# A change to a kernel

A Trainium2 kernel in Tile for eight cores. Each change is traced through the code before it is run; then its result is given, and at the end why.

## The inputs

From the reference program:

~~~python
kernel_name = 'mk_hybrid_d1_jaxref_r8_8713a9'
~~~

The reference program's inputs, by name, type and shape, before any split over the cores:

~~~text
L0_attn_a_x: bfloat16 [8, 256, 128]
L0_attn_a_Wq: bfloat16 [128, 128]
L0_attn_a_bq: bfloat16 [128]
L0_attn_a_Wk: bfloat16 [128, 128]
L0_attn_a_bk: bfloat16 [128]
L0_attn_a_Wv: bfloat16 [128, 128]
L0_attn_a_bv: bfloat16 [128]
L0_attn_a_Wo: bfloat16 [128, 128]
L0_attn_a_bo: bfloat16 [128]
L0_attn_b_W_K: bfloat16 [16, 64, 128]
L0_attn_b_W_Q: bfloat16 [16, 64, 128]
L0_attn_b_W_V: bfloat16 [16, 64, 128]
L0_attn_b_W_O: bfloat16 [128, 1024]
L0_ffn_centroids: bfloat16 [8, 128]
L0_ffn_ln_g: bfloat16 [8, 128]
L0_ffn_ln_b: bfloat16 [8, 128]
L0_ffn_w1: bfloat16 [8, 512, 128]
L0_ffn_b1: bfloat16 [8, 512]
L0_ffn_w2: bfloat16 [8, 128, 512]
L0_ffn_b2: bfloat16 [8, 128]
~~~

## The kernel

This version passes the check below.

~~~python
import contextlib
import math
import concourse.bass as bass
import concourse.tile as tile
from concourse import mybir
from concourse.masks import make_identity
BF = mybir.dt.bfloat16
F32 = mybir.dt.float32
U32 = mybir.dt.uint32
ALU = mybir.AluOpType
AF = mybir.ActivationFunctionType
AX = mybir.AxisListType
ET = mybir.EngineType
EPS = 1e-5
OFFS = [0, 1, 2, 4, 8, 16, 32, 64, 128]
CADD = 0.125
def input_shard_spec():
    return {"L0_attn_a_x": (("core_a", "core_b", "hbm"), None, None)}
def kernel(tc, ins, outs):
    nc = tc.nc
    I = {k.replace("L0_", ""): v[:] for k, v in ins.items()}
    with contextlib.ExitStack() as st:
        cp = st.enter_context(tc.sbuf_pool(name="cp", bufs=1))
        wp = st.enter_context(tc.sbuf_pool(name="wp", bufs=2))
        pp = st.enter_context(tc.psum_pool(name="pp", bufs=1))
        def big(name):
            return pp.tile([128, 512], F32, name=name, tag="big", bufs=5)
        def accp(name):
            return pp.tile([128, 512], F32, name=name, tag="acc", bufs=2)
        def tpp(name):
            return pp.tile([128, 512], F32, name=name, tag="tp", bufs=1)
        x0 = cp.tile([128, 2, 128], BF, name="x0")
        wa = cp.tile([128, 4, 128], BF, name="wa")
        rows = cp.tile([27, 128], BF, name="rows")
        b1r = cp.tile([128, 512], BF, name="b1r")
        wk = cp.tile([128, 4, 256], BF, name="wk")
        wq = cp.tile([128, 4, 256], BF, name="wq")
        won = cp.tile([128, 1024], BF, name="won")
        bo = cp.tile([1, 128], BF, name="bo")
        b2 = cp.tile([8, 128], BF, name="b2")
        idn = cp.tile([128, 128], BF, name="idn")
        nc.vector.memset(b1r[:], 0.0)
        nc.scalar.preload_act_table_set("natural_log_exp_and_others")
        nc.sync.dma_start(out=x0[:], in_=I["attn_a_x"][0].rearrange("(p c) d -> p c d", c=2))
        nc.scalar.dma_start(out=wa[:, 1, :], in_=I["attn_a_Wk"])
        nc.sync.dma_start(out=wa[:, 0, :], in_=I["attn_a_Wq"])
        nc.scalar.dma_start(out=wa[:, 2, :], in_=I["attn_a_Wv"])
        make_identity(nc, idn[:])
        for i, k in enumerate(["bq", "bk", "bv"]):
            nc.gpsimd.dma_start(out=rows[24 + i : 25 + i, :], in_=I["attn_a_" + k].unsqueeze(0))
        nc.gpsimd.dma_start(out=wq[:], in_=I["attn_b_W_Q"].rearrange("(j g) (p l) d -> (g p) j (l d)", g=4, l=2))
        nc.sync.dma_start(out=rows[0:8, :], in_=I["ffn_ln_g"])
        nc.sync.dma_start(out=rows[8:16, :], in_=I["ffn_ln_b"])
        nc.sync.dma_start(out=rows[16:24, :], in_=I["ffn_centroids"])
        nc.sync.dma_start(out=wk[:], in_=I["attn_b_W_K"].rearrange("(j g) (p l) d -> (g p) j (l d)", g=4, l=2))
        nc.sync.dma_start(out=wa[:, 3, :], in_=I["attn_a_Wo"])
        nc.sync.dma_start(out=b1r[0:8, :], in_=I["ffn_b1"])
        w1T = cp.tile([128, 8, 512], BF, name="w1T")
        for hf in range(2):
            nc.sync.dma_start_transpose(
                out=w1T[:, 4 * hf : 4 * hf + 4].rearrange("d e f -> d (e f)"),
                in_=I["ffn_w1"].rearrange("e f d -> (e f) d")[2048 * hf : 2048 * hf + 2048],
            )
        nc.sync.dma_start(out=bo[:], in_=I["attn_a_bo"].unsqueeze(0))
        nc.sync.dma_start(out=b2[:], in_=I["ffn_b2"])
        nc.sync.dma_start(out=won[:], in_=I["attn_b_W_O"])
        w2T = cp.tile([128, 4, 8, 128], BF, name="w2T")
        for c in range(4):
            nc.sync.dma_start_transpose(
                out=w2T[:, c].rearrange("f e d -> f (e d)"),
                in_=I["ffn_w2"].rearrange("e d f -> (e d) f")[:, c * 128 : (c + 1) * 128],
            )
        wvT = cp.tile([128, 1024], BF, name="wvT")
        nc.sync.dma_start_transpose(out=wvT[:], in_=I["attn_b_W_V"].rearrange("i h d -> (i h) d"))
        woT = cp.tile([128, 8, 128], BF, name="woT")
        idf = cp.tile([128, 128], F32, name="idf")
        sel = cp.tile([128, 8, 16, 8], BF, name="sel")
        bones = cp.tile([128, 16], BF, name="bones")
        ones1 = cp.tile([1, 128], BF, name="ones1")
        iota8 = cp.tile([128, 8], F32, name="iota8")
        kpad = cp.tile([128, 384], BF, name="kpad")
        vpad = cp.tile([128, 384], BF, name="vpad")
        vaug = cp.tile([128, 2, 16, 66], BF, name="vaug")
        wz = cp.tile([128, 512], BF, name="wz")
        cadd = cp.tile([128, 1], F32, name="cadd")
        eb = cp.tile([128, 8, 128], BF, name="eb")
        ex = cp.tile([128, 2, 10, 16], F32, name="ex")
        vec = cp.tile([128, 27], F32, name="vec")
        qv = cp.tile([128, 8], F32, name="qv")
        G = cp.tile([128, 8, 128], BF, name="G")
        waT = cp.tile([128, 4, 128], BF, name="waT")
        w1s = cp.tile([128, 8, 4, 128], BF, name="w1s")
        aT = cp.tile([128, 16, 128], BF, name="aT")
        gT = vec[:, 0:8]
        bT = vec[:, 8:16]
        centT = vec[:, 16:24]
        vqkv = vec[:, 24:27]
        def warm(n, pool=tpp, N=512):
            if n:
                pw = pool("pwarm")
                for _ in range(n):
                    nc.tensor.matmul(pw[:, 0:N], lhsT=wz[:, 0:128], rhs=wz[:, 0:N], start=True, stop=True)
        st.enter_context(tc.manual_schedule(engines={ET.PE, ET.Pool, ET.DVE, ET.Activation}))
        nc.vector.memset(wz[:], 0.0)
        nc.vector.memset(kpad[:, 0:128], 0.0)
        nc.vector.memset(vpad[:, 0:128], 0.0)
        nc.vector.memset(ones1[:], 1.0)
        nc.vector.memset(cadd[:], CADD)
        for e in range(8):
            nc.vector.memset(iota8[:, e : e + 1], float(e))
        nc.vector.tensor_copy(idf[:], idn[:])
        with nc.allow_low_precision("0/1 sums"):
            nc.vector.tensor_reduce(bones[:], idn[:].rearrange("p (h d) -> p h d", d=8), axis=AX.X, op=ALU.add)
        nc.gpsimd.memset(ex[:, :, 9, :], 256.0 - 9.0)
        nc.gpsimd.memset(vaug[:, :, :, 64:66], 1.0)
        nc.gpsimd.tensor_scalar(
            eb[:],
            idn[:, 0:8].unsqueeze(2).to_broadcast([128, 8, 128]),
            1.0 / (128 * CADD),
            1.0,
            op0=ALU.mult,
            op1=ALU.mult,
        )
        def stats(srcs, nm):
            s6 = wp.tile([128, 2, 6], F32, name="s6" + nm, tag="s6")
            mv = wp.tile([128, 2, 2], F32, name="mv" + nm, tag="mv")
            for c in range(2):
                nc.vector.bn_stats(s6[:, c, :], srcs[c])
            for c in range(2):
                nc.vector.bn_aggr(mv[:, c, :], s6[:, c, :])
            return mv
        def rsq(dst, src):
            nc.scalar.activation(dst, src, AF.Ln)
            nc.scalar.activation(dst, dst, AF.Exp, scale=-0.5)
        def norm(dst, srcs, mv, r):
            for c in range(2):
                nc.vector.tensor_scalar(
                    dst[:, c, :], srcs[c], mv[:, c, 0:1], r[:, c : c + 1], op0=ALU.subtract, op1=ALU.mult
                )
        def norm2(dst, srcs, mv, r):
            nb = wp.tile([128, 1], F32, name="nb", tag="nb")
            nc.vector.scalar_tensor_tensor(nb[:], mv[:, 1, 0:1], -1.0, r[:, 1:2], op0=ALU.mult, op1=ALU.mult)
            nc.vector.tensor_scalar(
                dst[:, 0, :], srcs[0], mv[:, 0, 0:1], r[:, 0:1], op0=ALU.subtract, op1=ALU.mult
            )
            nc.scalar.activation(dst[:, 1, :], srcs[1], AF.Identity, bias=nb[:], scale=r[:, 1:2])
        def to_feature(dst, src, nm):
            dv = dst[:].rearrange("d (p c) -> d c p", c=2)
            for c in range(2):
                p = big("pt" + nm)
                pb = p[:].bitcast(BF)
                nc.tensor.transpose(pb[:, 0:128], src[:, c, :], idn[:])
                if c == 0:
                    nc.vector.tensor_copy(dv[:, 0, :], pb[:, 0:128])
                else:
                    nc.scalar.activation(dv[:, 1, :], pb[:, 0:128], AF.Copy)
        def ln_norm(srcs, nm):
            mv = stats(srcs, nm)
            r = wp.tile([128, 2], F32, name="r" + nm, tag="r")
            nc.vector.tensor_scalar_add(r[:], mv[:, :, 1], EPS)
            rsq(r[:], r[:])
            xb = wp.tile([128, 2, 128], BF, name="xb" + nm, tag="xb")
            norm2(xb, srcs, mv, r)
            return xb
        def prep_A():
            pas = [big("pA") for _ in range(4)]
            for j in range(4):
                for l in range(2):
                    for g in range(4):
                        nc.tensor.matmul(
                            pas[g][:, j * 128 : (j + 1) * 128],
                            lhsT=wq[32 * g : 32 * g + 32, j, l * 128 : (l + 1) * 128],
                            rhs=wk[32 * g : 32 * g + 32, j, l * 128 : (l + 1) * 128],
                            start=(l == 0),
                            stop=(l == 1),
                            tile_position=(32 * g, 0),
                        )
            return pas
        def evac_A(pas, g):
            nc.scalar.activation(
                aT[:].rearrange("p (j g) b -> p g j b", g=4)[:, g], pas[g][:].rearrange("p (a b) -> p a b", a=4), AF.Copy
            )
        def prep_W(e):
            p = big("pW")
            nc.tensor.matmul(p[:], lhsT=G[:, e, :], rhs=w1T[:, e, :], start=True, stop=False)
            nc.tensor.matmul(p[:], lhsT=eb[:, e, :], rhs=b1r[:], start=False, stop=True)
            return p
        def evac_W(p, e, eng):
            d = w1s[:, e].rearrange("d c f -> d (c f)")
            if eng == "a":
                nc.scalar.activation(d, p[:], AF.Copy)
            else:
                nc.vector.tensor_copy(d, p[:])
        def prep_wo(g, eng):
            p = big("pwo")
            pb = p[:].bitcast(BF)
            for i in range(4):
                nc.tensor.transpose(
                    pb[:, i * 128 : (i + 1) * 128], won[:, (4 * g + i) * 128 : (4 * g + i + 1) * 128], idn[:]
                )
            d = woT[:, 4 * g : 4 * g + 4].rearrange("p a b -> p (a b)")
            if eng == "a":
                nc.scalar.activation(d, pb[:, 0:512], AF.Copy)
            else:
                nc.vector.tensor_copy(d, pb[:, 0:512])
        def attn_a():
            x = [x0[:, c, :] for c in range(2)]
            warm(7)
            pw = big("pw")
            pwb = pw[:].bitcast(BF)
            for i in (1, 0, 2):
                nc.tensor.transpose(pwb[:, i * 128 : (i + 1) * 128], wa[:, i, :], idn[:])
            xb = ln_norm(x, "a")
            xT = wp.tile([128, 256], BF, name="xTa", tag="xT")
            dv = xT[:].rearrange("d (p c) -> d c p", c=2)
            for c in range(2):
                p = big("pta")
                pb = p[:].bitcast(BF)
                nc.tensor.transpose(pb[:, 0:128], xb[:, c, :], idn[:])
                nc.vector.tensor_copy(dv[:, c, :], pb[:, 0:128])
            nc.scalar.activation(waT[:, 0:3].rearrange("p a b -> p (a b)"), pwb[:, 0:384], AF.Copy)
            pvc = big("pvec")
            pvb = pvc[:].bitcast(BF)
            nc.tensor.transpose(pvb[:, 0:27], rows[:], idn[0:27, 0:27])
            nc.vector.tensor_copy(vec[:], pvb[:, 0:27])
            pk = accp("pk")
            nc.tensor.matmul(pk[:, 0:256], lhsT=waT[:, 1, :], rhs=xT[:], start=True, stop=True)
            pq = accp("pq")
            nc.tensor.matmul(pq[:, 0:256], lhsT=waT[:, 0, :], rhs=xT[:], start=True, stop=True)
            pv = tpp("pv")
            nc.tensor.matmul(pv[:, 0:256], lhsT=waT[:, 2, :], rhs=xT[:], start=True, stop=True)
            nc.vector.tensor_scalar(qv[:], bT, 8.0 / 128, 0.0, op0=ALU.mult, op1=ALU.add)
            nc.vector.scalar_tensor_tensor(qv[:], gT, -1.0 / 128, qv[:], op0=ALU.mult, op1=ALU.add)
            q = wp.tile([128, 256], BF, name="q", tag="q")
            nc.scalar.activation(kpad[:, 128:384], pk[:, 0:256], AF.Identity, bias=vqkv[:, 1:2])
            nc.vector.tensor_scalar(q[:], pq[:, 0:256], vqkv[:, 0:1], 1.0 / math.sqrt(8.0), op0=ALU.add, op1=ALU.mult)
            vsum = wp.tile([128, 1], F32, name="vsum", tag="vsum")
            nc.scalar.activation(vpad[:, 128:384], pv[:, 0:256], AF.Identity, bias=vqkv[:, 2:3], accum_out=vsum[:])
            pas = prep_A()
            def mkG(e, eng):
                eng.tensor_scalar(G[:, e, :], idn[:], gT[:, e : e + 1], qv[:, e : e + 1], op0=ALU.mult, op1=ALU.add)
            mkG(0, nc.gpsimd)
            prod = wp.tile([128, 9, 256], BF, name="prod", tag="prod", bufs=1)
            order = [0, 2, 3, 4, 5, 6, 1, 7, 8]
            for i in order:
                o = OFFS[i]
                eng = nc.gpsimd if i in (7, 8) else nc.vector
                eng.tensor_mul(prod[:, i, :], q[:], kpad[:, 128 - o : 384 - o])
            for e in (1, 2, 3, 4):
                mkG(e, nc.gpsimd)
            nc.gpsimd.tensor_copy(
                sel[:], idn[:].rearrange("p (o h) -> p o h", o=8).unsqueeze(3).to_broadcast([128, 8, 16, 8])
            )
            for e in (5, 6, 7):
                mkG(e, nc.vector)
            for g in range(3):
                evac_A(pas, g)
            ps = tpp("ps")
            s4 = ps[:, 0:288].rearrange("p (c o h) -> p c o h", c=2, o=9)
            warm(2, accp, 256)
            for n, i in enumerate(order):
                if n:
                    warm(1, accp, 128)
                for c in range(2):
                    nc.tensor.matmul(
                        s4[:, c, i, :],
                        lhsT=prod[:, i, :].rearrange("d (p c) -> d c p", c=2)[:, c, :],
                        rhs=bones[:],
                        start=True,
                        stop=True,
                    )
            nc.scalar.activation(ex[:, :, 0:9, :], s4, AF.Exp)
            evac_A(pas, 3)
            pws = []
            for e in range(2):
                pws.append(prep_W(e))
            pw = tpp("pwo_a")
            nc.tensor.transpose(pw[:].bitcast(BF)[:, 0:128], wa[:, 3, :], idn[:])
            pws.append(prep_W(2))
            evac_W(pws[0], 0, "a")
            evac_W(pws[1], 1, "a")
            nc.scalar.activation(waT[:, 3, :], pw[:].bitcast(BF)[:, 0:128], AF.Copy)
            po = [accp("po0"), accp("po1")]
            for c in range(2):
                nc.tensor.matmul(po[c][:, 0:128], lhsT=idn[:], rhs=x0[:, c, :], start=True, stop=False)
                nc.tensor.matmul(po[c][:, 0:128], lhsT=ones1[:], rhs=bo[:], start=False, stop=False)
            z = wp.tile([128, 2, 16], F32, name="z", tag="z")
            nc.vector.tensor_reduce(z[:], ex[:].rearrange("p c o h -> p c h o"), axis=AX.X, op=ALU.add)
            nc.vector.reciprocal(z[:], z[:])
            w = wp.tile([128, 2, 10, 16], BF, name="w", tag="w")
            for c in range(2):
                nc.vector.scalar_tensor_tensor(
                    w[:, c, 0:9, :],
                    ex[:, c, 0:9, :],
                    -1.0,
                    z[:, c, :].unsqueeze(1).to_broadcast([128, 9, 16]),
                    op0=ALU.add,
                    op1=ALU.mult,
                )
            nc.scalar.activation(w[:, :, 9, :], z[:], AF.Copy)
            evac_W(pws[2], 2, "a")
            pts = [tpp("ptw0"), big("ptw1"), big("ptw2")]
            ptb = [p[:].bitcast(BF) for p in pts]
            for c in range(2):
                nc.tensor.transpose(ptb[c][:, 0:128], w[:, c, 0:8, :].rearrange("p o h -> p (o h)"), idn[:])
            for c in range(2):
                nc.tensor.transpose(
                    ptb[2][0:32, c * 128 : (c + 1) * 128],
                    w[:, c, 8:10, :].rearrange("p o h -> p (o h)"),
                    idn[:],
                )
            wT = wp.tile([128, 256], BF, name="wT", tag="wT")
            wT2 = wp.tile([32, 256], BF, name="wT2", tag="wT2")
            wTv = wT[:].rearrange("d (p c) -> d c p", c=2)
            nc.vector.tensor_copy(wTv[:, 0, :], ptb[0][:, 0:128])
            nc.scalar.activation(wTv[:, 1, :], ptb[1][:, 0:128], AF.Copy)
            nc.scalar.activation(
                wT2[:].rearrange("d (p c) -> d c p", c=2),
                ptb[2][0:32, 0:256].rearrange("d (c p) -> d c p", c=2),
                AF.Copy,
            )
            wv = wp.tile([128, 10, 256], BF, name="wv", tag="wv", bufs=1)
            for j in (2, 0, 3, 1, 4):
                pb = big("pb")
                pb9 = big("pb9") if j == 4 else None
                for h in range(2):
                    i = 2 * j + h
                    if i < 8:
                        nc.tensor.matmul(
                            pb[:, h * 256 : (h + 1) * 256],
                            lhsT=sel[:, i].rearrange("p h d -> p (h d)"),
                            rhs=wT[:],
                            start=True,
                            stop=True,
                        )
                    else:
                        nc.tensor.matmul(
                            (pb9 if h else pb)[:, 0:256],
                            lhsT=sel[0:32, i - 8].rearrange("p h d -> p (h d)"),
                            rhs=wT2[:],
                            start=True,
                            stop=True,
                        )
                if j in (1, 2, 3):
                    bcs = wp.tile([128, 512], BF, name="bcs", tag="bcs", bufs=3)
                    nc.scalar.activation(bcs[:], pb[:], AF.Copy)
                for h in range(2):
                    i = 2 * j + h
                    src = pb[:, h * 256 : (h + 1) * 256]
                    if i == 9:
                        nc.scalar.activation(wv[:, i, :], pb9[:, 0:256], AF.Copy, scale=vsum[:])
                        continue
                    o = OFFS[i]
                    if j in (1, 2, 3):
                        src = bcs[:, h * 256 : (h + 1) * 256]
                    eng = nc.gpsimd if i in (5, 7) else nc.vector
                    eng.tensor_mul(wv[:, i, :], src, vpad[:, 128 - o : 384 - o])
            pws.append(prep_W(3))
            for i in (4, 0, 1, 5, 6, 2, 3, 9, 7, 8):
                for c in range(2):
                    nc.tensor.matmul(
                        po[c][:, 0:128],
                        lhsT=wv[:, i, :].rearrange("d (p c) -> d c p", c=2)[:, c, :],
                        rhs=waT[:, 3, :],
                        start=False,
                        stop=(i == 8),
                    )
            for e in range(4, 8):
                pws.append(prep_W(e))
            evac_W(pws[3], 3, "a")
            evac_W(pws[4], 4, "a")
            x1 = cp.tile([128, 2, 128], F32, name="x1")
            return x1, [po[c][:, 0:128] for c in range(2)], pws
        def ffn(x, srcs, nm, odt, pws=None):
            s6 = wp.tile([128, 2, 6], F32, name="s6" + nm, tag="s6")
            mv = wp.tile([128, 2, 2], F32, name="mv" + nm, tag="mv")
            r4 = wp.tile([128, 2, 2], F32, name="r4" + nm, tag="r4")
            for c in range(2):
                nc.vector.bn_stats(s6[:, c, :], srcs[c])
            for c in range(2):
                nc.vector.bn_aggr(mv[:, c, :], s6[:, c, :])
                nc.vector.tensor_scalar(
                    r4[:, c, 0:1], mv[:, c, 1:2], 1.0 + EPS, EPS * EPS, op0=ALU.mult, op1=ALU.add
                )
                nc.vector.tensor_scalar_add(r4[:, c, 1:2], mv[:, c, 1:2], EPS)
                rsq(r4[:, c, :], r4[:, c, :])
            if pws is not None:
                evac_W(pws[5], 5, "a")
            else:
                warm(8)
            xb = wp.tile([128, 2, 128], BF, name="xb" + nm, tag="xb")
            xT = wp.tile([128, 2, 128], BF, name="xT" + nm, tag="xT")
            xh = wp.tile([128, 2, 128], F32, name="xh" + nm, tag="xh")
            acc = wp.tile([128, 2, 128], F32, name="acc" + nm, tag="acc")
            xhT = wp.tile([128, 256], F32, name="xhT" + nm, tag="xhT")
            xo = cp.tile([128, 2, 128], odt, name="xo" + nm)
            sl = wp.tile([128, 2, 8], F32, name="sl" + nm, tag="sl")
            slb = wp.tile([128, 2, 8], BF, name="slb" + nm, tag="slb")
            mx = wp.tile([128, 2, 8], F32, name="mx" + nm, tag="mx")
            al = wp.tile([128, 2], F32, name="al" + nm, tag="al")
            ix = wp.tile([128, 2, 8], U32, name="ix" + nm, tag="ix")
            ixf = wp.tile([128, 2], F32, name="ixf" + nm, tag="ixf")
            slT = wp.tile([8, 256], BF, name="slT" + nm, tag="slT")
            aff = wp.tile([128, 2, 8], F32, name="aff" + nm, tag="aff")
            hs = {}
            py = {}
            def nrm(dst, c, k):
                nc.vector.tensor_scalar(
                    dst[:, c, :], srcs[c], mv[:, c, 0:1], r4[:, c, k : k + 1], op0=ALU.subtract, op1=ALU.mult
                )
            def tr(c):
                p = big("pt" + nm)
                pb = p[:].bitcast(BF)
                nc.tensor.transpose(pb[:, 0:128], xb[:, c, :], idn[:])
                return pb[:, 0:128]
            def l1(hf, e, eng="a"):
                h = wp.tile([128, 4, 128], BF, name=f"h{hf}{e}" + nm, tag="h", bufs=4)
                ph = big("ph")
                for c in range(4):
                    nc.tensor.matmul(
                        ph[:, c * 128 : (c + 1) * 128], lhsT=w1s[:, e, c, :], rhs=xT[:, hf, :], start=True, stop=True
                    )
                hd = h[:].rearrange("p a b -> p (a b)")
                if eng == "d":
                    nc.vector.tensor_scalar_max(hd, ph[:], 0.0)
                else:
                    nc.scalar.activation(hd, ph[:], AF.Relu)
                hs[hf, e] = h
            def l2(hf, e):
                h = hs.pop((hf, e))
                if e % 4 == 0:
                    py[hf, e // 4] = accp("py")
                p = py[hf, e // 4]
                for c in range(4):
                    nc.tensor.matmul(
                        p[:, (e % 4) * 128 : (e % 4 + 1) * 128],
                        lhsT=h[:, c, :],
                        rhs=w2T[:, c, e, :],
                        start=(c == 0),
                        stop=(c == 3),
                    )
            def comb(hf, e, dst=None):
                p = py[hf, e // 4]
                nc.vector.scalar_tensor_tensor(
                    (acc if dst is None else dst)[:, hf, :],
                    p[:, (e % 4) * 128 : (e % 4 + 1) * 128],
                    sl[:, hf, e : e + 1],
                    acc[:, hf, :],
                    op0=ALU.mult,
                    op1=ALU.add,
                )
            def comb4(hf, g, dst=None):
                t4 = wp.tile([128, 4, 128], F32, name="t4" + nm, tag="t4")
                nc.vector.tensor_tensor(
                    t4[:],
                    py[hf, g][:].rearrange("p (a b) -> p a b", a=4),
                    sl[:, hf, 4 * g : 4 * g + 4].unsqueeze(2).to_broadcast([128, 4, 128]),
                    op=ALU.mult,
                )
                nc.gpsimd.tensor_add(t4[:, 0:2, :], t4[:, 0:2, :], t4[:, 2:4, :])
                nc.gpsimd.tensor_add(t4[:, 0, :], t4[:, 0, :], t4[:, 1, :])
                nc.gpsimd.tensor_add((acc if dst is None else dst)[:, hf, :], acc[:, hf, :], t4[:, 0, :])
            nrm(xb, 0, 0)
            nrm(xb, 1, 0)
            p0 = tr(0)
            nc.vector.tensor_scalar_add(xT[:, 0, :], p0, CADD)
            p1 = tr(1)
            nc.scalar.activation(xT[:, 1, :], p1, AF.Identity, bias=cadd[:])
            l1(0, 0)
            nrm(xh, 0, 1)
            nrm(xh, 1, 1)
            ptx = tpp("ptx" + nm)
            l1(0, 1, "d")
            for c in range(2):
                nc.tensor.transpose(ptx[:, c * 128 : (c + 1) * 128], xh[:, c, :], idf[:])
            nc.scalar.activation(xhT[:], ptx[:, 0:256], AF.Copy)
            l1(0, 2)
            pa = tpp("pa" + nm)
            for c in range(2):
                nc.tensor.matmul(
                    pa[:, c * 8 : (c + 1) * 8],
                    lhsT=xhT[:, c * 128 : (c + 1) * 128],
                    rhs=centT,
                    start=True,
                    stop=True,
                )
            for c in range(2):
                nc.scalar.activation(x[:, c, :], srcs[c], AF.Copy)
            nc.gpsimd.tensor_add(acc[:], x[:], xh[:])
            nc.vector.tensor_copy(aff[:].rearrange("p c e -> p (c e)"), pa[:, 0:16])
            for c in range(2):
                nc.vector.max(mx[:, c, :], aff[:, c, :])
            for c in range(2):
                nc.vector.max_index(ix[:, c, :], mx[:, c, :], aff[:, c, :])
            nc.vector.tensor_copy(ixf[:], ix[:, :, 0])
            l1(0, 3)
            l2(0, 0)
            nc.scalar.activation(al[:], mx[:, :, 0], AF.Exp, scale=-1.0)
            l1(0, 4)
            l2(0, 1)
            nc.vector.tensor_scalar_add(al[:], al[:], 1.0)
            nc.vector.reciprocal(al[:], al[:])
            for c in range(2):
                nc.vector.tensor_scalar(
                    sl[:, c, :], iota8[:], ixf[:, c : c + 1], al[:, c : c + 1], op0=ALU.is_equal, op1=ALU.mult
                )
            nc.vector.tensor_copy(slb[:], sl[:])
            l1(0, 5)
            l2(0, 2)
            if pws is not None:
                evac_W(pws[6], 6, "d")
                evac_W(pws[7], 7, "d")
            l1(0, 6)
            l2(0, 3)
            comb4(0, 0)
            pst = tpp("pst" + nm)
            pstb = pst[:].bitcast(BF)
            for c in range(2):
                nc.tensor.transpose(pstb[0:8, c * 128 : (c + 1) * 128], slb[:, c, :], idn[:])
            nc.vector.tensor_copy(slT[:], pstb[0:8, 0:256])
            l1(0, 7)
            l2(0, 4)
            l1(1, 0)
            l2(0, 5)
            pb2 = tpp("pb2" + nm)
            for c in range(2):
                nc.tensor.matmul(
                    pb2[:, c * 128 : (c + 1) * 128],
                    lhsT=slT[:, c * 128 : (c + 1) * 128],
                    rhs=b2[:],
                    start=True,
                    stop=True,
                )
            nc.vector.tensor_tensor(
                acc[:].rearrange("p c d -> p (c d)"), acc[:].rearrange("p c d -> p (c d)"), pb2[:, 0:256], op=ALU.add
            )
            l1(1, 1)
            l2(0, 6)
            l1(1, 2)
            l2(0, 7)
            comb4(0, 1, xo)
            l1(1, 3)
            l2(1, 0)
            comb(1, 0)
            l1(1, 4)
            l2(1, 1)
            comb(1, 1)
            l1(1, 5)
            l2(1, 2)
            comb(1, 2)
            l1(1, 6)
            l2(1, 3)
            comb(1, 3)
            l1(1, 7)
            l2(1, 4)
            comb(1, 4)
            l2(1, 5)
            comb(1, 5)
            l2(1, 6)
            comb(1, 6)
            l2(1, 7)
            comb(1, 7, xo)
            return xo
        def attn_b(x):
            xb = ln_norm([x[:, c, :] for c in range(2)], "b")
            xT = wp.tile([128, 256], BF, name="xTb", tag="xT")
            prep_wo(0, "a")
            prep_wo(1, "a")
            warm(4)
            to_feature(xT, xb, "b")
            y = wp.tile([128, 16, 256], BF, name="y", tag="y", bufs=1)
            e0 = wp.tile([128, 16, 256], BF, name="e0", tag="e0", bufs=1)
            e1 = wp.tile([128, 16, 128], BF, name="e1", tag="e1", bufs=1)
            zn = wp.tile([128, 2, 16, 64], BF, name="zn", tag="zn", bufs=1)
            zT = wp.tile([128, 8, 256], BF, name="zT", tag="zT", bufs=1)
            def yv(g):
                py = big("pY")
                for i in range(2):
                    nc.tensor.matmul(
                        py[:, i * 256 : (i + 1) * 256], lhsT=aT[:, 2 * g + i, :], rhs=xT[:], start=True, stop=True
                    )
                yd = y[:, 2 * g : 2 * g + 2, :].rearrange("p a b -> p (a b)")
                if g in (0, 2, 3, 5, 7):
                    nc.vector.tensor_copy(yd, py[:])
                else:
                    nc.scalar.activation(yd, py[:], AF.Copy)
            def causal(t, n):
                nc.gpsimd.affine_select(
                    out=t,
                    in_=t,
                    compare_op=ALU.is_ge,
                    fill=0.0,
                    base=0,
                    pattern=[[0, n], [1, 128]],
                    channel_multiplier=-1,
                )
            def sv0(g, i):
                ps = big("pS")
                h = 4 * g + 2 * i
                nc.tensor.matmul(
                    ps[:], lhsT=xT[:, 0:128], rhs=y[:, h : h + 2, :].rearrange("p a b -> p (a b)"), start=True, stop=True
                )
                nc.scalar.activation(e0[:, h : h + 2, :].rearrange("p a b -> p (a b)"), ps[:], AF.Exp, scale=0.125)
                causal(e0[:, h : h + 2, 0:128], 2)
            def sv1(g):
                ps = big("pS")
                h = 4 * g
                nc.tensor.matmul(
                    ps[:].rearrange("p (a b) -> p a b", a=4),
                    lhsT=xT[:, 128:256],
                    rhs=y[:, h : h + 4, 128:256],
                    start=True,
                    stop=True,
                )
                nc.scalar.activation(e1[:, h : h + 4, :].rearrange("p a b -> p (a b)"), ps[:], AF.Exp, scale=0.125)
                causal(e1[:, h : h + 4, :], 4)
            def sv(g):
                if g < 3:
                    sv0(g, 0)
                    sv0(g, 1)
                    sv1(g)
                else:
                    sv1(g)
                    sv0(g, 0)
                    sv0(g, 1)
            def av(g):
                pzs = []
                for c in range(2):
                    pz = accp("pz")
                    z4 = pz[:, 0:260].rearrange("p (h f) -> p h f", h=4)
                    for i in range(4):
                        h = 4 * g + i
                        nc.tensor.matmul(
                            z4[:, i, :],
                            lhsT=e0[:, h, c * 128 : (c + 1) * 128],
                            rhs=vaug[:, 0, h, 0:65],
                            start=True,
                            stop=(c == 0),
                        )
                        if c == 1:
                            nc.tensor.matmul(
                                z4[:, i, :], lhsT=e1[:, h, :], rhs=vaug[:, 1, h, 0:65], start=False, stop=True
                            )
                    pzs.append(z4)
                rzs = []
                for c in range(2):
                    rz = wp.tile([128, 4], F32, name="rz", tag="rz", bufs=4)
                    nc.vector.reciprocal(rz[:], pzs[c][:, :, 64])
                    rzs.append(rz)
                for c in range(2):
                    nc.vector.tensor_tensor(
                        zn[:, c, 4 * g : 4 * g + 4, :],
                        pzs[c][:, :, 0:64],
                        rzs[c][:].unsqueeze(2).to_broadcast([128, 4, 64]),
                        op=ALU.mult,
                    )
            def tz(g):
                pt = tpp("pzt")
                ptb = pt[:].bitcast(BF)
                for i in range(2):
                    for c in range(2):
                        nc.tensor.transpose(
                            ptb[:, (2 * i + c) * 128 : (2 * i + c + 1) * 128],
                            zn[:, c, 4 * g + 2 * i : 4 * g + 2 * i + 2, :].rearrange("p h f -> p (h f)"),
                            idn[:],
                        )
                nc.scalar.activation(
                    zT[:, 2 * g : 2 * g + 2, :].rearrange("p a b -> p (a b)"), ptb[:, 0:512], AF.Copy
                )
            def tz_last(g):
                pts = [big("pzt").bitcast(BF) if False else big("pzt")[:].bitcast(BF) for _ in range(2)]
                for c in range(2):
                    for i in range(2):
                        nc.tensor.transpose(
                            pts[i][:, c * 128 : (c + 1) * 128],
                            zn[:, c, 4 * g + 2 * i : 4 * g + 2 * i + 2, :].rearrange("p h f -> p (h f)"),
                            idn[:],
                        )
                nc.scalar.activation(zT[:, 2 * g, :], pts[0][:, 0:256], AF.Copy)
                nc.vector.tensor_copy(zT[:, 2 * g + 1, :], pts[1][:, 0:256])
            def vproj(j, hf):
                pv = big("pV")
                nc.tensor.matmul(
                    pv[:],
                    lhsT=xT[:, j * 128 : (j + 1) * 128],
                    rhs=wvT[:, hf * 512 : (hf + 1) * 512],
                    start=True,
                    stop=True,
                )
                nc.vector.tensor_copy(
                    vaug[:, j, 8 * hf : 8 * hf + 8, 0:64], pv[:].rearrange("p (h f) -> p h f", h=8)
                )
            yv(0)
            yv(1)
            yv(2)
            sv0(0, 0)
            sv0(0, 1)
            yv(3)
            sv1(0)
            vproj(0, 0)
            yv(4)
            sv0(1, 0)
            vproj(1, 0)
            sv0(1, 1)
            sv1(1)
            yv(5)
            yv(6)
            av(0)
            sv0(2, 0)
            sv0(2, 1)
            yv(7)
            tz(0)
            vproj(0, 1)
            sv1(2)
            vproj(1, 1)
            av(1)
            sv1(3)
            sv0(3, 0)
            sv0(3, 1)
            tz(1)
            av(2)
            tz(2)
            po = [big("poB0"), big("poB1")]
            def oproj(js):
                for c in range(2):
                    for j in js:
                        nc.tensor.matmul(
                            po[c][:, 0:128],
                            lhsT=zT[:, j, :].rearrange("d (p c) -> d c p", c=2)[:, c, :],
                            rhs=woT[:, j, :],
                            start=False,
                            stop=(j == 7),
                        )
            for c in range(2):
                nc.tensor.matmul(po[c][:, 0:128], lhsT=idf[:], rhs=x[:, c, :], start=True, stop=False)
            oproj(range(4))
            av(3)
            oproj(range(4, 6))
            warm(2)
            tz_last(3)
            oproj(range(6, 8))
            x3 = cp.tile([128, 2, 128], F32, name="x3")
            return x3, [po[c][:, 0:128] for c in range(2)]
        x1, src1, pws = attn_a()
        x2 = ffn(x1, src1, "f", F32, pws)
        x3, src3 = attn_b(x2)
        x4 = ffn(x3, src3, "g", BF)
        every = cp.tile([128, 8, 256], BF, name="every")
        with tc.collective(replica_groups=[list(range(8))], shared_outs=[every[:]], sems=1) as cc:
            (recv,) = cc.sems
            cc.remote_dma_broadcast_einops(
                every[:], x4[:].rearrange("p c d -> p (c d)"), remote_sem=recv, repeat="R p f -> S p R f"
            )
            cc.wait_inc(recv, 16, acquire=[every[:]])
        nc.sync.dma_start(out=outs[0][:].rearrange("r (p c) d -> p r (c d)", c=2), in_=every[:])
~~~

## The check

Each version is built for the chip and then run in the instruction-level simulator with its race detector on. The run must end, and the outputs must be finite and agree with the reference within bounds. A version can fail by a data race, a semaphore race, a deadlock, NaN or inf, wrong values, a read of memory that it has not written, or a refusal by the build. The simulator fills memory that was never written with NaN and refuses most reads of bytes that still belong to an earlier tile. Tile gives a tile its slot at its first write; tiles of one tag take their slots in the order in which the code first writes them, while other ready work may be reordered; a deadlock over slots is found when the kernel is built.

## Change 1, to the kernel above

~~~diff
--- before.py
+++ after.py
@@ -371,7 +371,7 @@
             evac_W(pws[4], 4, "a")
             x1 = cp.tile([128, 2, 128], F32, name="x1")
             return x1, [po[c][:, 0:128] for c in range(2)], pws
-        def ffn(x, srcs, nm, odt, pws=None):
+        def ffn(x, srcs, nm, odt, pws=None, hook=None):
             s6 = wp.tile([128, 2, 6], F32, name="s6" + nm, tag="s6")
             mv = wp.tile([128, 2, 2], F32, name="mv" + nm, tag="mv")
             r4 = wp.tile([128, 2, 2], F32, name="r4" + nm, tag="r4")
@@ -387,7 +387,7 @@
             if pws is not None:
                 evac_W(pws[5], 5, "a")
             else:
-                warm(8)
+                warm(7)
             xb = wp.tile([128, 2, 128], BF, name="xb" + nm, tag="xb")
             xT = wp.tile([128, 2, 128], BF, name="xT" + nm, tag="xT")
             xh = wp.tile([128, 2, 128], F32, name="xh" + nm, tag="xh")
@@ -439,16 +439,6 @@
                         start=(c == 0),
                         stop=(c == 3),
                     )
-            def comb(hf, e, dst=None):
-                p = py[hf, e // 4]
-                nc.vector.scalar_tensor_tensor(
-                    (acc if dst is None else dst)[:, hf, :],
-                    p[:, (e % 4) * 128 : (e % 4 + 1) * 128],
-                    sl[:, hf, e : e + 1],
-                    acc[:, hf, :],
-                    op0=ALU.mult,
-                    op1=ALU.add,
-                )
             def comb4(hf, g, dst=None):
                 t4 = wp.tile([128, 4, 128], F32, name="t4" + nm, tag="t4")
                 nc.vector.tensor_tensor(
@@ -461,19 +451,22 @@
                 nc.gpsimd.tensor_add(t4[:, 0, :], t4[:, 0, :], t4[:, 1, :])
                 nc.gpsimd.tensor_add((acc if dst is None else dst)[:, hf, :], acc[:, hf, :], t4[:, 0, :])
             nrm(xb, 0, 0)
-            nrm(xb, 1, 0)
             p0 = tr(0)
             nc.vector.tensor_scalar_add(xT[:, 0, :], p0, CADD)
-            p1 = tr(1)
-            nc.scalar.activation(xT[:, 1, :], p1, AF.Identity, bias=cadd[:])
             l1(0, 0)
             nrm(xh, 0, 1)
             nrm(xh, 1, 1)
             ptx = tpp("ptx" + nm)
-            l1(0, 1, "d")
             for c in range(2):
                 nc.tensor.transpose(ptx[:, c * 128 : (c + 1) * 128], xh[:, c, :], idf[:])
-            nc.scalar.activation(xhT[:], ptx[:, 0:256], AF.Copy)
+            if pws is None:
+                l1(0, 1, "d")
+                nc.scalar.activation(xhT[:], ptx[:, 0:256], AF.Copy)
+            else:
+                evac_W(pws[6], 6, "d")
+                evac_W(pws[7], 7, "d")
+                nc.scalar.activation(xhT[:], ptx[:, 0:256], AF.Copy)
+                l1(0, 1)
             l1(0, 2)
             pa = tpp("pa" + nm)
             for c in range(2):
@@ -484,15 +477,13 @@
                     start=True,
                     stop=True,
                 )
-            for c in range(2):
-                nc.scalar.activation(x[:, c, :], srcs[c], AF.Copy)
-            nc.gpsimd.tensor_add(acc[:], x[:], xh[:])
             nc.vector.tensor_copy(aff[:].rearrange("p c e -> p (c e)"), pa[:, 0:16])
             for c in range(2):
                 nc.vector.max(mx[:, c, :], aff[:, c, :])
             for c in range(2):
                 nc.vector.max_index(ix[:, c, :], mx[:, c, :], aff[:, c, :])
             nc.vector.tensor_copy(ixf[:], ix[:, :, 0])
+            nrm(xb, 1, 0)
             l1(0, 3)
             l2(0, 0)
             nc.scalar.activation(al[:], mx[:, :, 0], AF.Exp, scale=-1.0)
@@ -507,9 +498,11 @@
             nc.vector.tensor_copy(slb[:], sl[:])
             l1(0, 5)
             l2(0, 2)
-            if pws is not None:
-                evac_W(pws[6], 6, "d")
-                evac_W(pws[7], 7, "d")
+            p1 = tr(1)
+            nc.vector.tensor_scalar_add(xT[:, 1, :], p1, CADD)
+            for c in range(2):
+                nc.scalar.activation(x[:, c, :], srcs[c], AF.Copy)
+            nc.gpsimd.tensor_add(acc[:], x[:], xh[:])
             l1(0, 6)
             l2(0, 3)
             comb4(0, 0)
@@ -541,31 +534,37 @@
             comb4(0, 1, xo)
             l1(1, 3)
             l2(1, 0)
-            comb(1, 0)
             l1(1, 4)
             l2(1, 1)
-            comb(1, 1)
             l1(1, 5)
             l2(1, 2)
-            comb(1, 2)
+            if hook:
+                hook(0)
             l1(1, 6)
             l2(1, 3)
-            comb(1, 3)
+            comb4(1, 0)
             l1(1, 7)
-            l2(1, 4)
-            comb(1, 4)
-            l2(1, 5)
-            comb(1, 5)
-            l2(1, 6)
-            comb(1, 6)
-            l2(1, 7)
-            comb(1, 7, xo)
+            if hook:
+                hook(1)
+            for e in range(4, 8):
+                h = hs.pop((1, e))
+                p = accp("py") if e == 4 else big("py")
+                for c in range(4):
+                    nc.tensor.matmul(p[:, 0:128], lhsT=h[:, c, :], rhs=w2T[:, c, e, :], start=(c == 0), stop=(c == 3))
+                nc.vector.scalar_tensor_tensor(
+                    (xo if e == 7 else acc)[:, 1, :],
+                    p[:, 0:128],
+                    sl[:, 1, e : e + 1],
+                    acc[:, 1, :],
+                    op0=ALU.mult,
+                    op1=ALU.add,
+                )
             return xo
         def attn_b(x):
+            prep_wo(0, "a")
+            prep_wo(1, "a")
             xb = ln_norm([x[:, c, :] for c in range(2)], "b")
             xT = wp.tile([128, 256], BF, name="xTb", tag="xT")
-            prep_wo(0, "a")
-            prep_wo(1, "a")
             warm(4)
             to_feature(xT, xb, "b")
             y = wp.tile([128, 16, 256], BF, name="y", tag="y", bufs=1)
@@ -580,7 +579,7 @@
                         py[:, i * 256 : (i + 1) * 256], lhsT=aT[:, 2 * g + i, :], rhs=xT[:], start=True, stop=True
                     )
                 yd = y[:, 2 * g : 2 * g + 2, :].rearrange("p a b -> p (a b)")
-                if g in (0, 2, 3, 5, 7):
+                if g in (1, 2, 3, 5, 7):
                     nc.vector.tensor_copy(yd, py[:])
                 else:
                     nc.scalar.activation(yd, py[:], AF.Copy)
@@ -623,10 +622,10 @@
                     sv1(g)
                     sv0(g, 0)
                     sv0(g, 1)
-            def av(g):
+            def av(g, pool=accp):
                 pzs = []
                 for c in range(2):
-                    pz = accp("pz")
+                    pz = pool("pz")
                     z4 = pz[:, 0:260].rearrange("p (h f) -> p h f", h=4)
                     for i in range(4):
                         h = 4 * g + i
@@ -719,7 +718,6 @@
             sv0(3, 1)
             tz(1)
             av(2)
-            tz(2)
             po = [big("poB0"), big("poB1")]
             def oproj(js):
                 for c in range(2):
@@ -734,9 +732,10 @@
             for c in range(2):
                 nc.tensor.matmul(po[c][:, 0:128], lhsT=idf[:], rhs=x[:, c, :], start=True, stop=False)
             oproj(range(4))
-            av(3)
+            av(3, big)
+            tz(2)
             oproj(range(4, 6))
-            warm(2)
+            warm(1)
             tz_last(3)
             oproj(range(6, 8))
             x3 = cp.tile([128, 2, 128], F32, name="x3")
~~~

### Trace

1. Hunks in order.
 - `ffn(..., hook=None)`: new parameter, and neither visible call passes it.
 - `warm(8)` to `warm(7)`: tag "tp", only in the `pws is None` call.
 - `comb` deleted: it read `py` (tag "acc", 2 slots).
 - `nrm(xb, 1, 0)` moves from before `tr(0)` to after the `ixf` copy. `tr(1)` and the write of `xT[:, 1, :]` move to after `l2(0, 2)`, and that write goes from ACT to DVE.
 - `l1(0, 1)` is split by `pws`; `evac_W(pws[6])` and `evac_W(pws[7])` move up (tag "big", 5 slots).
 - The two `x[:, c, :]` copies from `srcs[c]`, with the Pool add into `acc`, move from before `l2(0, 0)` to after `l2(0, 2)`.
 - `comb4(1, 0)` replaces four `comb` calls; the last four experts get one "acc" tile and three "big" tiles.
 - attn_b: `prep_wo` goes before `ln_norm`; `yv(0)` evacuates on ACT and `yv(1)` on DVE; `av(3, big)`; `tz(2)` goes after `av(3)`; `warm(2)` to `warm(1)`.

2. `hook`: the calls are `ffn(x1, src1, "f", F32, pws)` and `ffn(x3, src3, "g", BF)`, so `if hook:` is false both times and nothing is emitted. `warm(7)` writes only its own "tp" tile. Closed.

3. Early evacuation of `pws[6]` and `pws[7]`. attn_a ends with `pws[3..7]` in the five "big" slots; 3 and 4 are evacuated there and 5 at the start of ffn. `tr(0)` and `l1(0, 0)` therefore find three slots, and the early DVE copies free two more. `l1(0, e)` reads `w1s[:, e]` for e = 6, 7 well after those copies. Their source matmuls were issued in attn_a. Closed.

4. `xT[:, 1, :]`: who writes it before `l1(1, 0)`? `nrm(xb, 1, 0)` writes `xb[:, 1, :]` from `srcs[1]`, `tr(1)` reads it, and `nc.vector.tensor_scalar_add(xT[:, 1, :], p1, CADD)` writes half 1. All three stand above `l1(1, 0)`, and every `l1(0, e)` reads only `xT[:, 0, :]`. DVE takes one PSUM input here, with a 16-bit read and an SBUF write, which the Trainium skill's PSUM page permits. Closed.

5. The moved `x` copies read `srcs[c]`. What tiles are those in the first ffn? attn_a returns `[po[c][:, 0:128] for c in range(2)]` with `po = [accp("po0"), accp("po1")]`. `accp` is `tag="acc", bufs=2`. So po0 and po1 fill both "acc" slots on entry to ffn "f". A slot is released only after every accessor of its tile.

6. Readers of po0/po1 in ffn "f", as now written: `bn_stats`, `nrm(xb, 0, 0)`, `nrm(xh, 0, 1)`, `nrm(xh, 1, 1)`, `nrm(xb, 1, 0)` (all DVE, all above `l2(0, 0)`), then `nc.scalar.activation(x[:, c, :], srcs[c], AF.Copy)`. The last pair now stands after `l2(0, 2)`. Before the change it stood before `l1(0, 3)` and `l2(0, 0)`.

7. Next claimant of "acc": `l2(0, 0)` runs `if e % 4 == 0: py[hf, e // 4] = accp("py")` and writes it with its first matmul. Both slots are held, so that PE matmul needs po0 or po1 released, hence at least one of the ACT copies done.

8. Can the ACT copies run before that matmul? `st.enter_context(tc.manual_schedule(engines={ET.PE, ET.Pool, ET.DVE, ET.Activation}))` covers PE and Activation and is entered before this code; its name and use say that these engines follow the written order. The Trainium skill's PSUM page states that the ScalarE queue is strict FIFO. ACT order from there, in ffn "f": relu of l1(0,3), `al` Exp, relu of l1(0,4), relu of l1(0,5), copy of x c=0, copy of x c=1. PE order: l1(0,3), l2(0,0), l1(0,4), l2(0,1), l1(0,5), l2(0,2), tr(1).

9. The chain by hand: l2(0,0) on PE waits for the copy on ACT; the copy stands behind `relu(ph)` of l1(0,4) and l1(0,5); these read `ph` from PE matmuls that stand behind l2(0,0). That is a closed cycle. The manual schedule of step 8 names PE too, so PE cannot step past it.

10. Could a reorder of the PE work alone open the cycle? `h` has `bufs=4`: l1(0,0), (0,1), (0,2), (0,3) take all four. `h` for e = 4 needs a slot freed by l2(0,0), which is the blocked consumer. So relu (0,4) cannot write even if its matmuls ran early. Only hoisting the two ACT copies over the relus would free a slot, and the manual schedule names Activation. The cycle stands under that reading; the body of `manual_schedule` is not printed, which leaves a small doubt.

11. Does the second ffn have the same cycle? There `po = [big("poB0"), big("poB1")]`, so "acc" is free of them: the last "acc" tiles are pz of `av(2)`, whose DVE reads come earlier. "big" has 3 slots left, and `ph` rotates through them, each freed by its own relu; `tr(1)` takes one of the three. No cycle there. The fault is confined to ffn "f", where the sources hold the "acc" tag.

12. The tail: `comb4(1, 0)` reads `py[1, 0]` and `sl[:, 1, 0:4]` after `l2(1, 3)`, and its Pool add writes `acc[:, 1, :]`, which the DVE `scalar_tensor_tensor` for e = 4 reads through tracked dependencies. Experts 4 to 7 use separate tiles, each a complete group `start=(c == 0)`, `stop=(c == 3)`, at 128 columns in its own bank. e = 7 writes `xo`. No name `comb` remains in use. Closed.

13. attn_b. `prep_wo` needs only `won` and `idn`. `yv(0)` and `yv(1)` just trade evacuation engines. `tz(2)` writes `zT[:, 4:6]` before `oproj(range(4, 6))`; `oproj(range(4))` reads j = 0..3, written by tz(0) and tz(1). For `av(3, big)`: poB0 and poB1 plus two pz make four "big"; `tz_last` takes the fifth and one pz slot, and pz c=0 is released by the DVE multiply that also makes the `zn` half its transpose needs. No cycle. Closed.

14. Weighing. The only fault found is the slot cycle in ffn "f": `accp("py")` in `l2(0, 0)` needs a slot of po0 or po1, whose last reader is the moved ACT copy, behind relus that need later PE matmuls. It depends on slots and fixed queue order, not on timing, so it is met when the kernel is built, before any value exists. Forecast: a deadlock over the "acc" slots.

Verdict before the run: it deadlocks (chance of passing: 5 in 100).

### Result

The version deadlocked.

~~~text
concourse.bass_interp.DeadlockException: Deadlock detected!
Tile py_525 (needed by I-526, InstMatmult from kernel.py::435) is waiting for a slot of tag 'acc' of pool 'pp' (bufs=2); all of that tag's slots are held by po0_348, po1_349.
If the tiles on a line above must be live at the same time, raise bufs= for their tag or give some of them another tag.
Core 0, ins I-527, InstMatmult from kernel.py::435 deadlocked waiting for instruction I-526, InstMatmult from kernel.py::435 to start in instruction I-527
Core 0, ins I-528, InstMatmult from kernel.py::435 deadlocked waiting for instruction I-527, InstMatmult from kernel.py::435 to start in instruction I-528
Core 0, ins I-533, InstMatmult from kernel.py::420 deadlocked waiting for instruction I-529, InstMatmult from kernel.py::435 to start in instruction I-533
Core 0, ins I-534, InstMatmult from kernel.py::420 deadlocked waiting for instruction I-533, InstMatmult from kernel.py::420 to start in instruction I-534
Core 0, ins I-535, InstMatmult from kernel.py::420 deadlocked waiting for instruction I-534, InstMatmult from kernel.py::420 to start in instruction I-535
Core 0, ins I-536, InstMatmult from kernel.py::420 deadlocked waiting for instruction I-533, InstMatmult from kernels/tile_own_3
~~~

## Trying a fix

Step 9 found this cycle: py_525, needed by matmul I-526 of l2(0, 0), waits for po0_348 or po1_349, the holders of both "acc" slots. The repair must put the two ACT copies of srcs[c] ahead of that claim and of the relus behind it.

~~~diff
--- before.py
+++ after.py
@@ -485,4 +485,6 @@
             nc.vector.tensor_copy(ixf[:], ix[:, :, 0])
             nrm(xb, 1, 0)
+            for c in range(2):
+                nc.scalar.activation(x[:, c, :], srcs[c], AF.Copy)
             l1(0, 3)
             l2(0, 0)
@@ -501,6 +503,4 @@
             p1 = tr(1)
             nc.vector.tensor_scalar_add(xT[:, 1, :], p1, CADD)
-            for c in range(2):
-                nc.scalar.activation(x[:, c, :], srcs[c], AF.Copy)
             nc.gpsimd.tensor_add(acc[:], x[:], xh[:])
             l1(0, 6)
~~~

Every reader of po0 and po1 now stands before l2(0, 0), and the copies follow only relus 0 to 2, whose matmuls PE has already passed. The Pool add stays late and reads x and xh, which nothing rewrites. Later, the four h slots and five "big" slots suffice by count, also for av(3, big). A second fault hidden in attn_b or the tail is the remaining risk, and it looks small. Chance of passing: 90 in 100.

The patched version passed the check.

The run confirms that the patched version completes the check, including the four "h" and five "big" slots and `av(3, big)`; it was not run on a chip. The patch cures the fault and gives up the copies' late place in both calls of `ffn`; the Pool add stays late. "follow only relus 0 to 2" is false: the copies also follow the `xhT` copy. The "must" in "The repair must put the two ACT copies" is too strong: by the cycle of step 9, one copy ahead of the Relu of `l1(0, 4)` could do.

## Why change 1 failed

The deciding rule is Tile's slot rule: a tile keeps its slot until its accessors are done, and a new tile takes one at its first write. Where `manual_schedule` holds both engines to the written order, as here, a wait for a slot therefore joins the written order of two engines into one chain. Before the change, both copies of `srcs[c]` stood ahead of `l1(0, 3)` and `l2(0, 0)`, so no Relu that they followed depended on the waiting matmul. The patch restores that relation.

On a chip. The build stops while the instructions are being ordered, so no program exists and nothing reaches a chip.

The trace in hindsight. Steps 5 to 10 decided it. Step 7 holds: one copy done would free one slot, since the other readers of po0 and of po1 all stand before `l2(0, 0)`.

Step 10 rested partly on the unprinted body of `manual_schedule`; the deadlock settles that doubt for these copies. Its claim that only hoisting "the two ACT copies" would free a slot is too strong: hoisting one would free one, as step 7 implies. Steps 11 and 13, on the second `ffn` and attn_b, were not reached in the failing run. The patched version retains the lines of attn_b and passes, so no deadlock arose there. It moves the copies in `ffn` for both calls, so it does not test step 11 as written.

To carry over. When a change moves the last access of a tile later, find the next first write of a tile with the same tag that finds no other slot free. Check that neither the moved access nor any instruction ahead of it on its own engine depends on that write.
